# A change to a kernel

A Trainium2 kernel in Tile. Each change is traced through the code before it is run; then its result is given, and at the end why.

## The inputs

From the reference program:

~~~python
kernel_name = 'mk_conv_seq_d2_conv_nchw96_679cf8'
~~~

The reference program's inputs, by name, type and shape:

~~~text
x: float32 [32, 96, 56, 56]
L0_conv_conv_w: float32 [96, 1, 7, 7]
L0_conv_conv_b: float32 [96]
L0_conv_ln_g: float32 [96]
L0_conv_ln_b: float32 [96]
L0_conv_w1: float32 [96, 384]
L0_conv_b1: float32 [384]
L0_conv_w2: float32 [384, 96]
L0_conv_b2: float32 [96]
L0_conv_layer_scale: float32 [96, 1, 1]
L1_conv_conv_w: float32 [96, 1, 5, 5]
L1_conv_conv_b: float32 [96]
L1_conv_x_proj_w: float32 [14, 96]
L1_conv_dt_w: float32 [96, 6]
L1_conv_dt_b: float32 [96]
L1_conv_A_logs: float32 [96, 4]
L1_conv_Ds: float32 [96]
~~~

## The kernel

This version passes the check below.

~~~python
from contextlib import ExitStack
import concourse.bass as bass
import concourse.tile as tile
from concourse import mybir
from concourse._compat import with_exitstack
from concourse.masks import make_identity
F32 = mybir.dt.float32
AF = mybir.ActivationFunctionType
ALU = mybir.AluOpType
PSUM = bass.MemoryType.PSUM
DRAM = bass.MemoryType.DRAM
B, C, H, W = 32, 96, 56, 56
B2, BI = 2, 16
ROWS = B2 * H
COLS = BI * W
HALF = COLS // 2
L = H * W
F = 4 * C
N, R = 4, 6
K1, K2 = 7, 5
WP = 2 * H - 1
CH = 784
NCH = L // CH
BK = CH // 2
LN_EPS = 1e-5
EPS = 1e-9
DG = C // 3
NG = 3
@with_exitstack
def convnext_then_scan_kernel(
    ctx: ExitStack,
    tc: tile.TileContext,
    x: bass.AP,
    c1w: bass.AP,
    c1b: bass.AP,
    ln_g: bass.AP,
    ln_b: bass.AP,
    w1: bass.AP,
    b1: bass.AP,
    w2: bass.AP,
    b2: bass.AP,
    ls: bass.AP,
    c2w: bass.AP,
    c2b: bass.AP,
    xp: bass.AP,
    xpT: bass.AP,
    dtwT: bass.AP,
    dtb: bass.AP,
    alog: bass.AP,
    ds: bass.AP,
    out: bass.AP,
):
    nc = tc.nc
    const = ctx.enter_context(tc.tile_pool(name="const", bufs=1))
    dram = ctx.enter_context(tc.tile_pool(name="dram", bufs=1, space=DRAM))
    conv1_d = dram.tile([C, ROWS, COLS], F32, name="conv1_d")
    block_d = dram.tile([C, ROWS, COLS], F32, name="block_d")
    conv2_d = dram.tile([C, ROWS, COLS], F32, name="conv2_d")
    rstd_d = dram.tile([ROWS, COLS], F32, name="rstd_d")
    taps1_d = dram.tile([C, WP * K1], F32, name="taps1_d")
    taps2_d = dram.tile([C, WP * K2], F32, name="taps2_d")
    def column(src, n, name):
        t = const.tile([n, 1], F32, name=name)
        nc.sync.dma_start(t, src.rearrange("(p o) -> p o", o=1))
        return t
    def across(src, parts, n, name):
        t = const.tile([parts, n], F32, name=name)
        nc.sync.dma_start(t, src.rearrange("(o n) -> o n", o=1).to_broadcast([parts, n]))
        return t
    ident = const.tile([128, 128], F32, name="ident")
    make_identity(nc, ident)
    eps_t = const.tile([128, 1], F32, name="eps_t")
    nc.gpsimd.memset(eps_t, LN_EPS)
    lift_t = const.tile([128, 2], F32, name="lift_t")
    nc.gpsimd.memset(lift_t[:, 0:1], -EPS)
    nc.gpsimd.memset(lift_t[:, 1:2], EPS)
    c1b_t = across(c1b, ROWS, C, "c1b_t")
    c2b_t = across(c2b, ROWS, C, "c2b_t")
    g_t = column(ln_g, C, "g_t")
    lnb_t = column(ln_b, C, "lnb_t")
    b2_t = column(b2, C, "b2_t")
    ls_t = column(ls, C, "ls_t")
    ls_b = across(ls, 128, C, "ls_b")
    dtb_t = column(dtb, C, "dtb_t")
    ds_t = column(ds, C, "ds_t")
    w1_t = const.tile([C, F], F32, name="w1_t")
    nc.sync.dma_start(w1_t, w1)
    b1_t = const.tile([128, 3], F32, name="b1_t")
    nc.sync.dma_start(b1_t, b1.rearrange("(f p) -> p f", p=128))
    w2_t = const.tile([128, 3, C], F32, name="w2_t")
    nc.sync.dma_start(w2_t, w2.rearrange("(f p) c -> p f c", p=128))
    xp_t = const.tile([R, C], F32, name="xp_t")
    nc.sync.dma_start(xp_t, xp[:R, :])
    xpT_t = const.tile([C, R + 2 * N], F32, name="xpT_t")
    nc.sync.dma_start(xpT_t, xpT)
    dtwT_t = const.tile([R, C], F32, name="dtwT_t")
    nc.sync.dma_start(dtwT_t, dtwT)
    a_t = const.tile([128, NG], F32, name="a_t")
    for n in range(N):
        nc.sync.dma_start(
            a_t[n * DG : (n + 1) * DG, :],
            alog[n * C : (n + 1) * C].rearrange("(g p) -> p g", p=DG),
        )
    w1c_t = const.tile([C, F], F32, name="w1c_t")
    b1p_t = const.tile([128, 3], F32, name="b1p_t")
    b2p_t = const.tile([C, 1], F32, name="b2p_t")
    wd_t = const.tile([C, C], F32, name="wd_t")
    bcw_t = const.tile([C, 32], F32, name="bcw_t")
    pick_t = const.tile([128, 128], F32, name="pick_t")
    sel_t = const.tile([128, DG], F32, name="sel_t")
    dsm_t = const.tile([C, C], F32, name="dsm_t")
    with tc.tile_pool(name="prep", bufs=1) as prep, tc.tile_pool(
        name="prep_ps", bufs=1, space=PSUM
    ) as prep_ps:
        for taps_d, cw, k, flip in ((taps1_d, c1w, K1, False), (taps2_d, c2w, K2, True)):
            kt = prep.tile([C, k * k], F32, name=f"kt{k}")
            nc.sync.dma_start(kt, cw)
            pad = prep.tile([C, WP * k], F32, name=f"pad{k}")
            nc.vector.memset(pad, 0.0)
            at = (H - 1 - k // 2) * k
            if flip:
                for i in range(k):
                    j = k - 1 - i
                    nc.vector.tensor_copy(
                        pad[:, at + i * k : at + (i + 1) * k], kt[:, j * k : (j + 1) * k]
                    )
            else:
                nc.vector.tensor_copy(pad[:, at : at + k * k], kt)
            nc.sync.dma_start(taps_d, pad)
        cen = prep.tile([C, C], F32, name="cen")
        nc.vector.tensor_scalar(cen, ident[:C, :C], -1.0 / C, None, ALU.add)
        w1g = prep.tile([C, F], F32, name="w1g")
        nc.vector.tensor_scalar(w1g, w1_t, g_t, None, ALU.mult)
        ps = prep_ps.tile([C, 512], F32, name="ps_w1")
        nc.tensor.matmul(ps[:, :F], lhsT=cen, rhs=w1g, start=True, stop=True)
        nc.vector.tensor_copy(w1c_t, ps[:, :F])
        ps = prep_ps.tile([128, 512], F32, name="ps_b1")
        for f in range(3):
            nc.tensor.matmul(
                ps[:, f : f + 1], lhsT=w1_t[:, f * 128 : (f + 1) * 128], rhs=lnb_t,
                start=True, stop=True,
            )
        nc.vector.tensor_add(b1p_t, ps[:, :3], b1_t)
        for f in range(3):
            nc.vector.tensor_mul(w2_t[:, f, :], w2_t[:, f, :], ls_b)
        nc.vector.tensor_mul(b2p_t, b2_t, ls_t)
        ps = prep_ps.tile([C, 512], F32, name="ps_wd")
        nc.tensor.matmul(ps[:, :C], lhsT=xp_t, rhs=dtwT_t, start=True, stop=True)
        nc.vector.tensor_copy(wd_t, ps[:, :C])
        nc.vector.memset(bcw_t, 0.0)
        nc.vector.tensor_copy(bcw_t[:, : 2 * N], xpT_t[:, R:])
        nc.vector.memset(pick_t, 0.0)
        for k in range(4):
            rows = slice(32 * k, 32 * k + 2 * N)
            for n in range(N):
                at = 32 * k + (k // 2) * N + n
                nc.vector.tensor_copy(
                    pick_t[rows, n * DG : (n + 1) * DG],
                    ident[rows, at : at + 1].to_broadcast([2 * N, DG]),
                )
        for n in range(N):
            rows = slice(n * DG, (n + 1) * DG)
            nc.vector.tensor_copy(sel_t[rows], ident[rows, rows])
        nc.vector.tensor_scalar(dsm_t, ident[:C, :C], ds_t, None, ALU.mult)
        nc.scalar.activation(a_t, a_t, AF.Exp)
        nc.vector.tensor_scalar(a_t, a_t, -1.0, None, ALU.mult)
    def convolve(src, taps_d, k, pool, psum, wts, c, load):
        wt = wts[c % len(wts)]
        for j in range(B2):
            rows = slice(j * H, (j + 1) * H)
            taps = bass.AP(taps_d.tensor, taps_d.offset + c * WP * k, [[k, H], [1, H * k]])
            load.dma_start(
                wt[rows, j * H * k : (j + 1) * H * k],
                taps,
            )
        xt = pool.tile([ROWS, COLS], F32, name=f"xt{k}_{c}", tag="xt")
        nc.sync.dma_start(xt, src[c])
        xv = xt.rearrange("p (b w) -> p b w", w=W)
        wv = wt.rearrange("p (m k) -> p m k", k=k)
        ps = psum.tile([ROWS, 2, 512], F32, name=f"ps{k}_{c}", tag="ps")
        mid = k // 2
        order = [mid] + [i for i in range(k) if i != mid]
        for i, kw in enumerate(order):
            dx = kw - mid
            lo, hi = max(0, -dx), W - max(0, dx)
            for s in range(2):
                pv = ps[:, s, :HALF].rearrange("p (b w) -> p b w", w=W)
                nc.tensor.matmul(
                    pv[:, :, lo:hi],
                    lhsT=wv[:, :, kw],
                    rhs=xv[:, s * (BI // 2) : (s + 1) * (BI // 2), lo + dx : hi + dx],
                    start=(i == 0),
                    stop=(i == k - 1),
                )
        return ps
    def two(t):
        return t.rearrange("p (s q) -> p s q", s=2)
    with tc.tile_pool(name="c1", bufs=3) as pool, tc.tile_pool(
        name="c1k", bufs=1
    ) as keep, tc.tile_pool(name="c1_ps", bufs=4, space=PSUM) as psum:
        wts = [keep.tile([ROWS, ROWS * K1], F32, name=f"wt1_{i}") for i in range(3)]
        for t in wts:
            nc.vector.memset(t, 0.0)
        first = keep.tile([ROWS, COLS], F32, name="first")
        acc1 = keep.tile([ROWS, COLS], F32, name="acc1")
        acc2 = keep.tile([ROWS, COLS], F32, name="acc2")
        nc.vector.memset(acc1, 0.0)
        nc.vector.memset(acc2, 0.0)
        for c in range(C):
            ps = convolve(x, taps1_d, K1, pool, psum, wts, c, nc.sync)
            ht = first if c == 0 else pool.tile([ROWS, COLS], F32, name=f"ht_{c}", tag="ht")
            nc.scalar.activation(
                two(ht), ps[:, :, :HALF], AF.Identity, bias=c1b_t[:, c : c + 1], scale=1.0
            )
            nc.gpsimd.dma_start(conv1_d[c], ht)
            if c:
                dt = pool.tile([ROWS, COLS], F32, name=f"dt_{c}", tag="dt")
                nc.vector.tensor_sub(dt, ht, first)
                nc.vector.tensor_add(acc1, acc1, dt)
                nc.scalar.activation(dt, dt, AF.Square)
                nc.vector.tensor_add(acc2, acc2, dt)
        sq = keep.tile([ROWS, COLS], F32, name="sq")
        nc.vector.tensor_mul(sq, acc1, acc1)
        nc.vector.scalar_tensor_tensor(
            acc2, in0=sq, scalar=-1.0 / C, in1=acc2, op0=ALU.mult, op1=ALU.add
        )
        nc.vector.tensor_scalar(acc2, acc2, 1.0 / C, 0.0, ALU.mult, ALU.max)
        nc.scalar.activation(acc2, acc2, AF.Sqrt, bias=eps_t[:ROWS], scale=1.0)
        nc.vector.reciprocal(acc1, acc2)
        nc.sync.dma_start(rstd_d, acc1)
    with tc.tile_pool(name="mlp", bufs=3) as pool, tc.tile_pool(
        name="mlp_h", bufs=3, space=PSUM
    ) as ps_h, tc.tile_pool(name="mlp_o", bufs=1, space=PSUM) as ps_o:
        for row in range(ROWS):
            j, m = divmod(row, H)
            xrow = j * H + H - 1 - m
            ht = pool.tile([C, COLS], F32, name=f"h_{row}", tag="h")
            nc.sync.dma_start(ht, conv1_d[:, row, :])
            rt = pool.tile([C, COLS], F32, name=f"r_{row}", tag="r")
            nc.sync.dma_start(rt, rstd_d[row : row + 1, :].to_broadcast([C, COLS]))
            xt = pool.tile([C, COLS], F32, name=f"x_{row}", tag="x")
            nc.sync.dma_start(xt, x[:, xrow, :])
            nc.vector.tensor_mul(ht, ht, rt)
            gs = []
            for f in range(3):
                ph = ps_h.tile([128, 2, 512], F32, name=f"ph_{row}_{f}", tag="ph")
                for s in range(2):
                    nc.tensor.matmul(
                        ph[:, s, :HALF],
                        lhsT=w1c_t[:, f * 128 : (f + 1) * 128],
                        rhs=ht[:, s * HALF : (s + 1) * HALF],
                        start=True,
                        stop=True,
                    )
                gt = pool.tile([128, COLS], F32, name=f"g_{row}_{f}", tag="g", bufs=6)
                nc.scalar.activation(
                    two(gt), ph[:, :, :HALF], AF.Gelu, bias=b1p_t[:, f : f + 1], scale=1.0
                )
                gs.append(gt)
            po = ps_o.tile([C, 2, 512], F32, name=f"po_{row}", tag="po")
            for f in range(3):
                for s in range(2):
                    nc.tensor.matmul(
                        po[:, s, :HALF],
                        lhsT=w2_t[:, f, :],
                        rhs=gs[f][:, s * HALF : (s + 1) * HALF],
                        start=(f == 0),
                        stop=(f == 2),
                    )
            ot = pool.tile([C, COLS], F32, name=f"o_{row}", tag="o")
            nc.vector.scalar_tensor_tensor(
                two(ot), in0=po[:, :, :HALF], scalar=b2p_t, in1=two(xt), op0=ALU.add, op1=ALU.add
            )
            nc.gpsimd.dma_start(block_d[:, row, :], ot)
    with tc.tile_pool(name="c2", bufs=3) as pool, tc.tile_pool(
        name="c2k", bufs=1
    ) as keep, tc.tile_pool(name="c2_ps", bufs=4, space=PSUM) as psum:
        wts = [keep.tile([ROWS, ROWS * K2], F32, name=f"wt2_{i}") for i in range(3)]
        for t in wts:
            nc.vector.memset(t, 0.0)
        for c in range(C):
            ps = convolve(block_d, taps2_d, K2, pool, psum, wts, c, nc.sync)
            st = pool.tile([ROWS, COLS], F32, name=f"st_{c}", tag="st")
            nc.scalar.activation(
                two(st), ps[:, :, :HALF], AF.Silu, bias=c2b_t[:, c : c + 1], scale=1.0
            )
            nc.gpsimd.dma_start(conv2_d[c], st)
    with tc.tile_pool(name="sc", bufs=2) as pool, tc.tile_pool(
        name="sc_k", bufs=1, space=PSUM
    ) as ps_k, tc.tile_pool(name="sc_ps", bufs=2, space=PSUM) as ps_bc, tc.tile_pool(
        name="sc_y", bufs=1, space=PSUM
    ) as ps_y:
        pin = tc.keep_in_program_order
        pv = ps_k.tile([128, 1024], F32, name="pv")
        nc.vector.memset(pv, 0.0)
        zero = pv[:, 1023:1024].to_broadcast([128, CH])
        run = pv[:, :CH]
        steps = B * NCH
        units = steps * NG
        xts: dict = {}
        dus: dict = {}
        bns: dict = {}
        bts: dict = {}
        cts: dict = {}
        reps: dict = {}
        ready: dict = {}
        done: dict = {}
        pys: dict = {}
        carry: dict = {}
        def load(b):
            j, i = divmod(b, BI)
            xt = pool.tile([C, L], F32, name=f"xs_{b}", tag="xs", bufs=3)
            pin(nc.sync.dma_start(
                xt.rearrange("p (h w) -> p h w", w=W),
                conv2_d[:, j * H : (j + 1) * H, i * W : (i + 1) * W],
            ))
            xts[b] = xt
        def tokens(k):
            b, q = divmod(k, NCH)
            return xts[b][:, q * CH : (q + 1) * CH]
        def product(ps, wt, xt, start=True, stop=True):
            for s in range(2):
                pin(nc.tensor.matmul(
                    ps[:, s, :BK], lhsT=wt, rhs=xt[:, s * BK : (s + 1) * BK],
                    start=start, stop=stop,
                ))
        def delta(k):
            pz = ps_bc.tile([128, 2, 512], F32, name=f"pz_{k}", tag="bc")
            product(pz[:C], wd_t, tokens(k))
            du = pool.tile([C, 2, CH], F32, name=f"du_{k}", tag="du", bufs=5)
            o, z = two(du[:, 0, :]), pz[:C, :, :BK]
            pin(nc.scalar.activation(o, z, AF.Softplus, bias=dtb_t, scale=1.0))
            dus[k] = du
        def rows_bc(k):
            pn = ps_bc.tile([128, 2, 512], F32, name=f"pn_{k}", tag="bc")
            for i in range(4):
                at = (i % 2) * BK
                pin(nc.tensor.matmul(
                    pn[32 * i : 32 * i + 32, 0, :BK], lhsT=bcw_t, rhs=tokens(k)[:, at : at + BK],
                    start=True, stop=True, tile_position=(0, 32 * i),
                ))
            bn = pool.tile([128, BK], F32, name=f"bn_{k}", tag="bn", bufs=5)
            pin(nc.scalar.copy(bn, pn[:, 0, :BK]))
            bns[k] = bn
        def delta_x(k):
            pin(nc.gpsimd.tensor_mul(dus[k][:, 1, :], dus[k][:, 0, :], tokens(k)))
        def spread_bc(k):
            bn = bns.pop(k)
            pk = [ps_bc.tile([128, 2, 512], F32, name=f"pk_{k}_{i}", tag="bc") for i in range(2)]
            for i in range(4):
                rows = slice(32 * i, 32 * i + 2 * N)
                pin(nc.tensor.matmul(
                    pk[i // 2][:, i % 2, :BK], lhsT=pick_t[rows], rhs=bn[rows],
                    start=True, stop=True, tile_position=(32 * i, 0),
                ))
            bt = pool.tile([128, CH], F32, name=f"bt_{k}", tag="bt", bufs=2)
            ct = pool.tile([128, CH], F32, name=f"ct_{k}", tag="ct", bufs=3)
            pin(nc.scalar.copy(two(bt), pk[0][:, :, :BK]))
            pin(nc.scalar.copy(two(ct), pk[1][:, :, :BK]))
            bts[k], cts[k] = bt, ct
        def spread_du(i):
            k, g = divmod(i, NG)
            rep = pool.tile([128, 2, CH], F32, name=f"rep_{i}", tag="rep", bufs=4)
            for n in range(N):
                pin(nc.sync.dma_start(
                    rep[n * DG : (n + 1) * DG], dus[k][g * DG : (g + 1) * DG]
                ))
            reps[i] = rep
        def decay(i):
            k, g = divmod(i, NG)
            da = pool.tile([128, CH], F32, name=f"da_{i}", tag="da", bufs=5)
            pin(nc.scalar.activation(da, reps[i][:, 0, :], AF.Exp, scale=a_t[:, g : g + 1]))
            pin(nc.scalar.activation(da, da, AF.Relu, bias=lift_t[:, 0:1], scale=1.0))
            pin(nc.scalar.activation(da, da, AF.Identity, bias=lift_t[:, 1:2], scale=1.0))
            ready[i] = da
        def drive(i):
            ut = pool.tile([128, CH], F32, name=f"u_{i}", tag="u", bufs=5)
            pin(nc.gpsimd.tensor_mul(ut, reps.pop(i)[:, 1, :], bts[i // NG]))
            ready[i] = ready[i], ut
        def scan(i):
            k, g = divmod(i, NG)
            q = k % NCH
            da, ut = ready.pop(i)
            pin(nc.vector.tensor_tensor_scan(
                run, da, zero, carry["p", g] if q else 1.0 / EPS, ALU.mult, ALU.add
            ))
            if q < NCH - 1:
                cp = pool.tile([128, 1], F32, name=f"cp_{i}", tag=f"cp{g}")
                pin(nc.vector.tensor_copy(cp, run[:, CH - 1 : CH]))
                carry["p", g] = cp
            pin(nc.vector.scalar_tensor_tensor(
                run, in0=run, scalar=1.0, in1=ut, op0=ALU.min, op1=ALU.mult
            ))
            ht = pool.tile([128, CH], F32, name=f"hs_{i}", tag="hs", bufs=5)
            pin(nc.vector.tensor_tensor_scan(
                ht, da, run, carry["h", g] if q else 0.0, ALU.mult, ALU.add
            ))
            carry["h", g] = ht[:, CH - 1 : CH]
            done[i] = ht
        def weigh(i):
            hc = pool.tile([128, CH], F32, name=f"hc_{i}", tag="hc", bufs=3)
            pin(nc.gpsimd.tensor_mul(hc, done.pop(i), cts[i // NG]))
            done[i] = hc
        def gather(i):
            k, g = divmod(i, NG)
            if g == 0:
                pys[k] = ps_y.tile([C, 2, 512], F32, name=f"py_{k}", tag="py")
                product(pys[k], dsm_t, tokens(k), stop=False)
            hc = done.pop(i)
            for s in range(2):
                pin(nc.tensor.matmul(
                    pys[k][g * DG : (g + 1) * DG, s, :BK], lhsT=sel_t,
                    rhs=hc[:, s * BK : (s + 1) * BK], start=False, stop=True,
                    tile_position=(0, g * DG),
                ))
        def store(k):
            b, q = divmod(k, NCH)
            yt = pool.tile([C, CH], F32, name=f"y_{k}", tag="y")
            pin(nc.scalar.copy(two(yt), pys.pop(k)[:, :, :BK]))
            pin(nc.sync.dma_start(out[b, :, q * CH : (q + 1) * CH], yt))
        PER = NCH * NG
        for i in range(-9, units + 3):
            b, at = divmod(i + 9, PER)
            if b < B:
                if at == 0:
                    if b == 0:
                        load(0)
                        load(1)
                    for q in range(2):
                        delta(b * NCH + q)
                if at == 1:
                    for q in range(2, NCH):
                        delta(b * NCH + q)
                    for q in range(2):
                        rows_bc(b * NCH + q)
                if at == 2:
                    for q in range(2, NCH):
                        rows_bc(b * NCH + q)
                if at == 8 and b + 2 < B:
                    load(b + 2)
            if 0 <= i - 1 < units:
                weigh(i - 1)
            if b < B and 1 <= at <= NCH:
                delta_x(b * NCH + at - 1)
            if 0 <= i + 6 < units:
                spread_du(i + 6)
            if 0 <= i + 3 < units:
                decay(i + 3)
            if (i + 4) % NG == 0 and 0 <= (i + 4) // NG < steps:
                spread_bc((i + 4) // NG)
            if 0 <= i + 3 < units:
                drive(i + 3)
            if i >= 2 and (i - 2) % NG == NG - 1:
                store((i - 2) // NG)
            if 0 <= i < units:
                scan(i)
            if 0 <= i - 1 < units:
                gather(i - 1)
def kernel(**inputs):
    import numpy as np
    import concourse.bacc as bacc
    from concourse.bass_utils import run_bass_kernel_spmd
    v = {k: np.asarray(a) for k, a in inputs.items()}
    laid = {
        "x": v["x"].reshape(B2, BI, C, H, W).transpose(2, 0, 3, 1, 4).reshape(C, ROWS, COLS),
        "c1w": v["L0_conv_conv_w"].reshape(C, K1 * K1),
        "c1b": v["L0_conv_conv_b"],
        "ln_g": v["L0_conv_ln_g"],
        "ln_b": v["L0_conv_ln_b"],
        "w1": v["L0_conv_w1"],
        "b1": v["L0_conv_b1"],
        "w2": v["L0_conv_w2"],
        "b2": v["L0_conv_b2"],
        "ls": v["L0_conv_layer_scale"].reshape(C),
        "c2w": v["L1_conv_conv_w"].reshape(C, K2 * K2),
        "c2b": v["L1_conv_conv_b"],
        "xp": v["L1_conv_x_proj_w"],
        "xpT": v["L1_conv_x_proj_w"].T,
        "dtwT": v["L1_conv_dt_w"].T,
        "dtb": v["L1_conv_dt_b"],
        "alog": v["L1_conv_A_logs"].T.reshape(N * C),
        "ds": v["L1_conv_Ds"],
    }
    nc = bacc.Bacc("TRN2", target_bir_lowering=False, num_devices=1)
    arrays, args = {}, []
    for name, a in laid.items():
        a = np.ascontiguousarray(a)
        arrays[f"in_{name}_dram"] = a
        args.append(
            nc.dram_tensor(
                f"in_{name}_dram", a.shape, mybir.dt.from_np(a.dtype), kind="ExternalInput"
            ).ap()
        )
    args.append(nc.dram_tensor("out_0_dram", (B, C, L), F32, kind="ExternalOutput").ap())
    with tile.TileContext(nc) as tc:
        convnext_then_scan_kernel(tc, *args)
    r = run_bass_kernel_spmd(nc, [arrays], core_ids=[0])
    return r.results[0]["out_0_dram"].reshape(B, C, H, W)
~~~

## The check

Each version is built for the chip and then run in the instruction-level simulator with its race detector on. The run must end, and the outputs must be finite and agree with the reference within bounds. A version can fail by a data race, a semaphore race, a deadlock, NaN or inf, wrong values, a read of memory that it has not written, or a refusal by the build. The simulator fills memory that was never written with NaN and refuses most reads of bytes that still belong to an earlier tile. Tile gives a tile its slot at its first write; tiles of one tag take their slots in the order in which the code first writes them, while other ready work may be reordered; a deadlock over slots is found when the kernel is built.

## Change 1, to the kernel above

~~~diff
--- before.py
+++ after.py
@@ -20,6 +20,7 @@
 K1, K2 = 7, 5
 WP = 2 * H - 1
 CH = 784
+NI = 4
 NCH = L // CH
 BK = CH // 2
 LN_EPS = 1e-5
@@ -306,44 +307,55 @@
         ready: dict = {}
         done: dict = {}
         pys: dict = {}
-        carry: dict = {}
-        def load(b):
+        pzs: dict = {}
+        carry_p = pool.tile([128, NI * NG], F32, name="carry_p", bufs=1)
+        carry_h = pool.tile([128, NI * NG], F32, name="carry_h", bufs=1)
+        def place(k):
+            p, i = divmod(k, NI)
+            return p // NCH * NI + i, p % NCH
+        def load(p):
+            b, q = place(p * NI)
             j, i = divmod(b, BI)
-            xt = pool.tile([C, L], F32, name=f"xs_{b}", tag="xs", bufs=3)
+            hq = H // NCH
+            xt = pool.tile([C, hq, NI * W], F32, name=f"xs_{p}", tag="xs", bufs=3)
             pin(nc.sync.dma_start(
-                xt.rearrange("p (h w) -> p h w", w=W),
-                conv2_d[:, j * H : (j + 1) * H, i * W : (i + 1) * W],
+                xt,
+                conv2_d[:, j * H + q * hq : j * H + (q + 1) * hq, i * W : (i + NI) * W],
             ))
-            xts[b] = xt
-        def tokens(k):
-            b, q = divmod(k, NCH)
-            return xts[b][:, q * CH : (q + 1) * CH]
-        def product(ps, wt, xt, start=True, stop=True):
+            xts[p] = xt
+        def tokens(k, s):
+            p, i = divmod(k, NI)
+            hh = H // NCH // 2
+            rows = slice(s * hh, (s + 1) * hh) if s is not None else slice(None)
+            return xts[p][:, rows, i * W : (i + 1) * W]
+        def half(ps, s):
+            return ps[:, s, :BK].rearrange("p (h w) -> p h w", w=W)
+        def product(ps, wt, k, start=True, stop=True):
             for s in range(2):
                 pin(nc.tensor.matmul(
-                    ps[:, s, :BK], lhsT=wt, rhs=xt[:, s * BK : (s + 1) * BK],
-                    start=start, stop=stop,
+                    half(ps, s), lhsT=wt, rhs=tokens(k, s), start=start, stop=stop
                 ))
+        def delta_in(k):
+            pzs[k] = ps_bc.tile([128, 2, 512], F32, name=f"pz_{k}", tag="bc")
+            product(pzs[k][:C], wd_t, k)
         def delta(k):
-            pz = ps_bc.tile([128, 2, 512], F32, name=f"pz_{k}", tag="bc")
-            product(pz[:C], wd_t, tokens(k))
             du = pool.tile([C, 2, CH], F32, name=f"du_{k}", tag="du", bufs=5)
-            o, z = two(du[:, 0, :]), pz[:C, :, :BK]
+            o, z = two(du[:, 0, :]), pzs.pop(k)[:C, :, :BK]
             pin(nc.scalar.activation(o, z, AF.Softplus, bias=dtb_t, scale=1.0))
             dus[k] = du
         def rows_bc(k):
             pn = ps_bc.tile([128, 2, 512], F32, name=f"pn_{k}", tag="bc")
             for i in range(4):
-                at = (i % 2) * BK
                 pin(nc.tensor.matmul(
-                    pn[32 * i : 32 * i + 32, 0, :BK], lhsT=bcw_t, rhs=tokens(k)[:, at : at + BK],
+                    half(pn[32 * i : 32 * i + 32], 0), lhsT=bcw_t, rhs=tokens(k, i % 2),
                     start=True, stop=True, tile_position=(0, 32 * i),
                 ))
             bn = pool.tile([128, BK], F32, name=f"bn_{k}", tag="bn", bufs=5)
             pin(nc.scalar.copy(bn, pn[:, 0, :BK]))
             bns[k] = bn
         def delta_x(k):
-            pin(nc.gpsimd.tensor_mul(dus[k][:, 1, :], dus[k][:, 0, :], tokens(k)))
+            d, u = (dus[k][:, i, :].rearrange("p (h w) -> p h w", w=W) for i in range(2))
+            pin(nc.gpsimd.tensor_mul(u, d, tokens(k, None)))
         def spread_bc(k):
             bn = bns.pop(k)
             pk = [ps_bc.tile([128, 2, 512], F32, name=f"pk_{k}_{i}", tag="bc") for i in range(2)]
@@ -367,45 +379,49 @@
                 ))
             reps[i] = rep
         def decay(i):
-            k, g = divmod(i, NG)
             da = pool.tile([128, CH], F32, name=f"da_{i}", tag="da", bufs=5)
+            g = i % NG
             pin(nc.scalar.activation(da, reps[i][:, 0, :], AF.Exp, scale=a_t[:, g : g + 1]))
+            ready[i] = da
+        def clamp(i):
+            da = ready[i]
             pin(nc.scalar.activation(da, da, AF.Relu, bias=lift_t[:, 0:1], scale=1.0))
             pin(nc.scalar.activation(da, da, AF.Identity, bias=lift_t[:, 1:2], scale=1.0))
-            ready[i] = da
         def drive(i):
             ut = pool.tile([128, CH], F32, name=f"u_{i}", tag="u", bufs=5)
             pin(nc.gpsimd.tensor_mul(ut, reps.pop(i)[:, 1, :], bts[i // NG]))
             ready[i] = ready[i], ut
         def scan(i):
             k, g = divmod(i, NG)
-            q = k % NCH
+            (b, q), col = place(k), k % NI * NG + g
             da, ut = ready.pop(i)
             pin(nc.vector.tensor_tensor_scan(
-                run, da, zero, carry["p", g] if q else 1.0 / EPS, ALU.mult, ALU.add
+                run, da, zero, carry_p[:, col : col + 1] if q else 1.0 / EPS, ALU.mult, ALU.add
             ))
             if q < NCH - 1:
-                cp = pool.tile([128, 1], F32, name=f"cp_{i}", tag=f"cp{g}")
-                pin(nc.vector.tensor_copy(cp, run[:, CH - 1 : CH]))
-                carry["p", g] = cp
+                pin(nc.vector.tensor_copy(carry_p[:, col : col + 1], run[:, CH - 1 : CH]))
             pin(nc.vector.scalar_tensor_tensor(
                 run, in0=run, scalar=1.0, in1=ut, op0=ALU.min, op1=ALU.mult
             ))
-            ht = pool.tile([128, CH], F32, name=f"hs_{i}", tag="hs", bufs=5)
+            ht = pool.tile([128, CH], F32, name=f"hs_{i}", tag="hs", bufs=3)
             pin(nc.vector.tensor_tensor_scan(
-                ht, da, run, carry["h", g] if q else 0.0, ALU.mult, ALU.add
+                ht, da, run, carry_h[:, col : col + 1] if q else 0.0, ALU.mult, ALU.add
             ))
-            carry["h", g] = ht[:, CH - 1 : CH]
             done[i] = ht
         def weigh(i):
+            k, g = divmod(i, NG)
+            q, col = place(k)[1], k % NI * NG + g
             hc = pool.tile([128, CH], F32, name=f"hc_{i}", tag="hc", bufs=3)
-            pin(nc.gpsimd.tensor_mul(hc, done.pop(i), cts[i // NG]))
+            ht = done.pop(i)
+            pin(nc.gpsimd.tensor_mul(hc, ht, cts[k]))
+            if q < NCH - 1:
+                pin(nc.gpsimd.tensor_copy(carry_h[:, col : col + 1], ht[:, CH - 1 : CH]))
             done[i] = hc
         def gather(i):
             k, g = divmod(i, NG)
             if g == 0:
                 pys[k] = ps_y.tile([C, 2, 512], F32, name=f"py_{k}", tag="py")
-                product(pys[k], dsm_t, tokens(k), stop=False)
+                product(pys[k], dsm_t, k, stop=False)
             hc = done.pop(i)
             for s in range(2):
                 pin(nc.tensor.matmul(
@@ -414,48 +430,53 @@
                     tile_position=(0, g * DG),
                 ))
         def store(k):
-            b, q = divmod(k, NCH)
+            b, q = place(k)
             yt = pool.tile([C, CH], F32, name=f"y_{k}", tag="y")
             pin(nc.scalar.copy(two(yt), pys.pop(k)[:, :, :BK]))
             pin(nc.sync.dma_start(out[b, :, q * CH : (q + 1) * CH], yt))
-        PER = NCH * NG
-        for i in range(-9, units + 3):
-            b, at = divmod(i + 9, PER)
-            if b < B:
-                if at == 0:
-                    if b == 0:
-                        load(0)
-                        load(1)
-                    for q in range(2):
-                        delta(b * NCH + q)
-                if at == 1:
-                    for q in range(2, NCH):
-                        delta(b * NCH + q)
-                    for q in range(2):
-                        rows_bc(b * NCH + q)
-                if at == 2:
-                    for q in range(2, NCH):
-                        rows_bc(b * NCH + q)
-                if at == 8 and b + 2 < B:
-                    load(b + 2)
-            if 0 <= i - 1 < units:
-                weigh(i - 1)
-            if b < B and 1 <= at <= NCH:
-                delta_x(b * NCH + at - 1)
-            if 0 <= i + 6 < units:
-                spread_du(i + 6)
-            if 0 <= i + 3 < units:
-                decay(i + 3)
-            if (i + 4) % NG == 0 and 0 <= (i + 4) // NG < steps:
-                spread_bc((i + 4) // NG)
-            if 0 <= i + 3 < units:
-                drive(i + 3)
-            if i >= 2 and (i - 2) % NG == NG - 1:
-                store((i - 2) // NG)
+        def at_step(i, fn):
+            if i % NG == 0 and 0 <= i // NG < steps:
+                fn(i // NG)
+        def at_unit(i, fn):
             if 0 <= i < units:
-                scan(i)
-            if 0 <= i - 1 < units:
-                gather(i - 1)
+                fn(i)
+        PER = NI * NG
+        PC = steps // NI
+        for i in range(-10, units + 3):
+            p, at = divmod(i + 10, PER)
+            first = p * NI
+            if at == 8 and p + 2 < PC:
+                load(p + 2)
+            at_unit(i + 6, spread_du)
+            if i >= 2:
+                at_step(i - 4, store)
+            at_unit(i - 1, weigh)
+            if p < PC and at == 0:
+                if p == 0:
+                    load(0)
+                    load(1)
+            at_step(i + 4, spread_bc)
+            if p < PC and at == 0:
+                delta_in(first)
+                delta_in(first + 1)
+            at_unit(i + 3, decay)
+            if p < PC and at == 1:
+                delta(first)
+                delta(first + 1)
+                delta_in(first + 2)
+                delta_in(first + 3)
+            at_unit(i + 3, clamp)
+            if p < PC and at == 1:
+                delta(first + 2)
+                delta(first + 3)
+            if p < PC and 1 <= at <= NI:
+                delta_x(first + at - 1)
+            if p < PC and 2 <= at <= 3:
+                rows_bc(first + 2 * at - 4)
+                rows_bc(first + 2 * at - 3)
+            at_unit(i + 3, drive)
+            at_unit(i, scan)
+            at_unit(i - 1, gather)
 def kernel(**inputs):
     import numpy as np
     import concourse.bacc as bacc
~~~

### Trace

1. The diff, in order.
- `NI = 4` is added; a step k becomes (pass p, image i in a group of 4).
- `carry` is replaced by SBUF tiles `carry_p` and `carry_h`, [128, 12], bufs=1. `pzs` is new.
- `load(p)` fills `xs`, now [96, 14, 224], tag "xs", bufs=3.
- `tokens`, `half`, `product` now take strided 3-D views.
- `delta` is split into `delta_in` (PE, tag "bc") and `delta` (ACT). `rows_bc` and `delta_x` take the new views.
- `decay` is split, with `clamp` taking the last two activations.
- `scan` reads and writes carry columns; "hs" drops from 5 to 3 bufs. `weigh` adds a GpSimd copy into `carry_h`.
- `store` uses `place`. The main loop starts at -10 and is reordered.

2. Indices. `place(k)`: k=0..3 gives b=0..3, q=0; k=4 gives (0,1); k=15 gives (3,3); k=16 gives (4,0); k=127 gives p=31, so b=28+3=31, q=3. All 32×4 pairs occur once. `load(p)` takes b=p//4*4, so `i` is one of 0, 4, 8, 12 and `i + NI` is at most 16. Rows are j*56+q*14 to +14, and columns are i*56 to +224. Source and tile are both [96,14,224].

3. Views. `tokens(k, s)` has 7 rows by 56 columns = 392 = BK. `half` splits 392 by w=56 into the same [*,7,56]. Flat token order is h*56+w, so chunk q of 784 is rows 14q to 14q+14, matching `out[b, :, q * CH : ...]`. `delta_x` uses [96,14,56] for all three operands, all in SBUF, which is legal for GpSimd. Each matmul output stays inside one 2 KiB bank (1568 bytes). `rows_bc` keeps i%2 as its half and 32*i as its output partition. Values agree.

4. Carries: is any column read before it is written? Column = k%4*3+g, so the same column recurs at k+4, which is the same image with q+1. With q=0 the initial value is a constant. `scan` at q=0 writes `carry_p[:, col]` from `run` before the min overwrites it. `carry_h` is written in `weigh(i)` at iteration i+1 and read by `scan(i+12)`. The next group starts at q=0 again and ignores old values. Unit 0 writes column 0 and unit 12 reads it. The writer is GpSimd and the reader Vector, with both accesses on one tracked tile, so a semaphore is generated. Closed by `if q else 0.0` and `if q < NCH - 1`. If tracking covered the whole tile, `weigh(i-1)` still precedes `scan(i)` in the code, so only waits are added.

5. "hs" with 3 bufs: `scan(i)` writes the slot of hs(i-3). Its readers are the multiply and copy of `weigh(i-3)`, at iteration i-2. No view of `ht` is kept as a carry any more, so the slot is free. "hc" has 3: hc(i-4)'s gather ran at iteration i-3, and hc(i-1) is written at iteration i. Fine.

6. "bc", 2 slots of 2 banks; with `pv` 2 and `py` 2 that makes 8 banks. At at==0 (i=12p-10): `spread_bc(4p-2)` fills both slots, and its ACT copies follow at once. Then `delta_in(4p)` and `delta_in(4p+1)` take both. At at==1: ACT `delta` of these two, then `delta_in(4p+2)` and (4p+3), `clamp`, and their `delta`. `spread_bc` does not fall here, since (12p-9+4)%3=1. At at==2: `rows_bc` of 4p, 4p+1. At at==3: `spread_bc(4p-1)`, then `rows_bc` of 4p+2, 4p+3. Every third allocation has its freeing ACT read earlier in ACT's order. No cycle.

7. "du" with 5: at at==1 (i=12p-9) four are written. `spread_du` handles unit 12p-3, of step 4p-1, so du(4p-1) stays live, making 5. du(4p+3) takes du(4p-2)'s slot, whose last unit 12p-4 was spread at i=12p-10. `delta_x(4p)` is at at==1 and its spread at at==4; `delta_x(4p+3)` is at at==4 and its spread at at==13. Written before read.

8. "bn" with 5: at at==3 bn(4p-1) is read by `spread_bc` before bn(4p+2) and bn(4p+3) are written; at most 4 are live. bn(4p) is read at i=12p-4. "rep" with 4: rep(i+6) takes rep(i+2)'s slot, and `drive(i+2)` ran one iteration earlier. "da" with 5: units i to i+3 are live. "bt" with 2: `spread_bc(k)` at i=3k-4 takes bt(k-2), last driven at i=3k-7. "ct" with 3: ct(k-3) is last weighed at i=3k-6. Fine.

9. "xs" with 3: `load(p + 2)` at at==8 is i=12p-2 and needs xs(p-1). The last reader of xs(p-1) is the product of step 4p-1 in `gather(12p-3)`, reached by `at_unit(i - 1, gather)` at the end of the same i=12p-2. For p=1: i=10, load(3), gather(9). The load is therefore written ahead of its slot's last reader. In the old loop at==8 was i=12b-1, one iteration after that gather. Can this close a cycle?

10. The product's needs: on PE, `gather(12p-4)` from i=12p-3 comes before it (no `spread_bc` at i=12p-2, since 12p+2 is not a multiple of 3). It needs the `py` slot, freed by the ACT copy of `store(4p-2)`, also at i=12p-2. That copy needs `gather(12p-4)`, earlier ACT work up to clamp(12p) at i=12p-3, and a "y" slot freed by the store DMA of step 4p-4, long before. clamp(12p) needs rep(12p), spread at i=12p-6. None of these stands behind the load on the sync queue; behind it are only `spread_du(12p+4)`, first used at i=12p+1, and the DMA of y(4p-2). With order kept per engine, PE passes and the load then proceeds. Only if `keep_in_program_order` orders scheduling across all engines would the load block its own release. Its body is not printed, so this stays a possibility and not a shown fault.

11. Ends of the loop: i runs to 386; store(127) is at i=385, after gather(383) at i=384. `p < PC` guards p=32, 33. `store(k)` at i=3k+4 precedes the product of k+1 at the same i, so one `py` buffer suffices. First trips: load(0) at i=-10, delta(0) at -9, spread_du(0) at -6, spread_bc(0) at -4, decay(0) at -3, scan(0) at 0. The name `first` is rebound only after the first phase has used its tile.

12. Operands and space: initial values are [128,1] SBUF columns starting at partition 0, as `cp` was. The GpSimd copy touches SBUF only, within the rule of the Trainium skill's PSUM page that GpSimd cannot touch PSUM. Space falls by 6272 bytes from "hs", while the carries add little.

13. Weighing: values, carries and ring counts hold. The riskiest new access is `load(p + 2)` over xs(p-1), ahead of `at_unit(i - 1, gather)`. It closes because that product depends on nothing queued behind the load. The forecast is a pass, with a build-time slot deadlock as the remaining risk.

Verdict before the run: it passes the check (chance of passing: 76 in 100).

### Result

The version passed the check.

## Why change 1 passed

A near version deadlocked:

~~~text
DeadlockException: Deadlock detected!
Tile pk_2_0_8342 (needed by I-8344, InstMatmult from kernel.py::364) is waiting for a slot of tag 'bc' of pool 'sc_ps' (bufs=2); all of that tag's slots are held by pz_4_8336, pz_5_8339.
Tile rep_9_8365 (needed by I-8366, InstDMACopy from kernel.py::377) is waiting for a slot of tag 'rep' of pool 'sc' (bufs=4); all of that tag's slots are held by rep_5_8267, rep_6_8288, rep_7_8304, rep_8_8328.
If the tiles on a line above must be live at the same time, raise bufs= for their tag or give some of them another tag.
  line 515, in kernel: with tile.TileContext(nc) as tc:
~~~

From that version to this one:

~~~diff
--- before.py
+++ after.py
@@ -456,7 +456,8 @@
                     load(0)
                     load(1)
+            at_step(i + 4, spread_bc)
+            if p < PC and at == 0:
                 delta_in(first)
                 delta_in(first + 1)
-            at_step(i + 4, spread_bc)
             at_unit(i + 3, decay)
             if p < PC and at == 1:
~~~

The easiest break is tag "bc" (2 slots) at `at == 0`, where `spread_bc` wants both slots and the two `delta_in` calls want both as well. The pz tiles are read only by `delta`, one trip later at `at == 1`. The pk tiles are read by two `nc.scalar.copy` calls inside `spread_bc` itself.

The passing order puts `at_step(i + 4, spread_bc)` first, so the copies that free pk are already ahead in pinned ACT order when `delta_in` asks.

The near version had `delta_in(first)` and `delta_in(first + 1)` first. At i=2 (p=1), pz_4 and pz_5 took both slots. `spread_bc(2)` then needed pk_2_0, while the freeing `delta(4)` and `delta(5)` stood at i=3, behind pk_2's copies in ACT order. The message names this state: pk_2_0 waiting, slots held by pz_4 and pz_5.

The rep line most likely follows from it: `decay(5)`, which reads rep_5, stands behind those copies in ACT order, so rep_5 keeps the slot that rep_9 needs.

Deciding rule, from the task text, the message and the code's `pin`: slots go in first-write order, and a held slot must be freed by work not pinned behind the waiter. The near version gave no program, so nothing reached a chip.

The trace in hindsight. The forecast was right. Step 6 decided it: at `at == 0`, `spread_bc(4p-2)` "fills both slots, and its ACT copies follow at once", then `delta_in` takes both. The recount agrees: i=12p-10 gives step 4p-2, which is `spread_bc(2)` at p=1. Step 6 did not say that swapping those two calls would close a cycle.

Step 10 left open whether `keep_in_program_order`, whose body is not printed, could make `load(p + 2)` block the `gather(12p-3)` that frees xs(p-1). The pass settles that for the build.

To carry over. When a tile's write and its freeing read are split across loop trips on a small shared tag with pinned order, check every other user of that tag placed between them: if the long-lived tiles leave it too few slots and their freeing read is pinned behind it, issue its own freeing read before the long-lived tiles take the slots, or raise `bufs=` or give some of them another tag.
